# Causal linear attention: leaving out state work in the first and last chunk of each sequence, with the matching semaphore counts

A Trainium2 kernel in raw Bass, reviewed for correctness before it was run.

## The reference

~~~python
import numpy as np
import jax
import jax.numpy as jnp
def _softmax(x, axis=-1):
    return jax.nn.softmax(x, axis=axis)
def _gelu(x):
    return jax.nn.gelu(x, approximate=True)
def _silu(x):
    return jax.nn.silu(x)
def _sigmoid(x):
    return jax.nn.sigmoid(x)
def _layernorm(x, axis=-1, eps=1e-05):
    m = jnp.mean(x, axis=axis, keepdims=True)
    v = jnp.var(x, axis=axis, keepdims=True)
    return (x - m) / jnp.sqrt(v + eps)
def _scatter_add(tgt, idx, src, axis=0):
    return tgt.at[idx].add(src)
def _segment_sum(src, seg, n):
    return jax.ops.segment_sum(src, seg, n)
kernel_name = 'mk_sandwich_d1_jaxref_r4_bcf184'
def setup_inputs(seed: int=0):
    np.random.seed(seed)
    _w = jnp.asarray
    def _L0_attn_setup():
        import jax, jax.numpy as jnp
        import numpy as np
        EPS = 1e-06
        CHUNK = 128
        def elu_plus_one(x):
            return jax.nn.elu(x) + 1.0
        def causal_linear_attention(q, k, v):
            B, S, D = q.shape
            sq = elu_plus_one(q)
            sk = elu_plus_one(k)
            N = S // CHUNK
            sq_c = sq.reshape(B, N, CHUNK, D).transpose(1, 0, 2, 3)
            sk_c = sk.reshape(B, N, CHUNK, D).transpose(1, 0, 2, 3)
            v_c = v.reshape(B, N, CHUNK, D).transpose(1, 0, 2, 3)
            mask = jnp.tril(jnp.ones((CHUNK, CHUNK), dtype=q.dtype))
            def step(carry, inp):
                S_kv, z = carry
                sqi, ski, vi = inp
                A = jnp.einsum('bid,bjd->bij', sqi, ski) * mask
                num = jnp.einsum('bij,bje->bie', A, vi) + jnp.einsum('bid,bde->bie', sqi, S_kv)
                den = A.sum(-1) + jnp.einsum('bid,bd->bi', sqi, z)
                out = num / jnp.clip(den, EPS, None)[..., None]
                S_kv = S_kv + jnp.einsum('bcd,bce->bde', ski, vi)
                z = z + ski.sum(axis=1)
                return ((S_kv, z), out)
            init = (jnp.zeros((B, D, D), q.dtype), jnp.zeros((B, D), q.dtype))
            _, outs = jax.lax.scan(step, init, (sq_c, sk_c, v_c))
            return outs.transpose(1, 0, 2, 3).reshape(B, S, D)
        key = jax.random.key(seed)
        ks = jax.random.split(key, 8)
        B, S, D = (2, 512, 256)
        scale = 1.0 / np.sqrt(D)
        return {'hidden_states': jax.random.normal(ks[0], (B, S, D), jnp.float32), 'w_q': jax.random.normal(ks[1], (D, D), jnp.float32) * scale, 'w_k': jax.random.normal(ks[2], (D, D), jnp.float32) * scale, 'w_v': jax.random.normal(ks[3], (D, D), jnp.float32) * scale, 'w_o': jax.random.normal(ks[4], (D, D), jnp.float32) * scale, 'gate': jnp.zeros((1,), jnp.float32), 'memory': jax.random.uniform(ks[5], (D, D), jnp.float32) * 0.01, 'memory_norm': jax.random.uniform(ks[6], (D,), jnp.float32)}
    _L0_attn_in = _L0_attn_setup()
    def _L0_ffn_setup():
        import jax, jax.numpy as jnp
        import numpy as np
        B, T, H = (2, 512, 256)
        I = 1024
        HEADS = 4
        RET = 128
        NUM_EXPERTS = 1024
        NUM_KEYS = 64
        K = 8
        key = jax.random.key(seed)
        ks = jax.random.split(key, 7)
        return {'hidden_states': jax.random.normal(ks[0], (B, T, H), jnp.float32), 'W_up': jax.random.normal(ks[1], (I, H), jnp.float32) * 0.02, 'W_down': jax.random.normal(ks[2], (H, I), jnp.float32) * 0.02, 'W_q': jax.random.normal(ks[3], (HEADS * RET, H), jnp.float32) * 0.02, 'keys': jax.random.normal(ks[4], (HEADS, NUM_KEYS, 2, RET // 2), jnp.float32) * 0.02, 'down_embed': jax.random.normal(ks[5], (NUM_EXPERTS, H), jnp.float32) * 0.02, 'up_embed': jax.random.normal(ks[6], (NUM_EXPERTS, H), jnp.float32) * 0.02}
    _L0_ffn_in = _L0_ffn_setup()
    _d = {'L0_attn_hidden_states': _L0_attn_in['hidden_states'], 'L0_attn_w_q': _L0_attn_in['w_q'], 'L0_attn_w_k': _L0_attn_in['w_k'], 'L0_attn_w_v': _L0_attn_in['w_v'], 'L0_attn_w_o': _L0_attn_in['w_o'], 'L0_attn_gate': _L0_attn_in['gate'], 'L0_attn_memory': _L0_attn_in['memory'], 'L0_attn_memory_norm': _L0_attn_in['memory_norm'], 'L0_ffn_W_up': _L0_ffn_in['W_up'], 'L0_ffn_W_down': _L0_ffn_in['W_down'], 'L0_ffn_W_q': _L0_ffn_in['W_q'], 'L0_ffn_keys': _L0_ffn_in['keys'], 'L0_ffn_down_embed': _L0_ffn_in['down_embed'], 'L0_ffn_up_embed': _L0_ffn_in['up_embed']}
    _x0 = _d['L0_attn_hidden_states']
    _d['L0_attn_hidden_states'] = jax.random.normal(jax.random.fold_in(jax.random.key(seed), 1), (8, 2048, 256), dtype=_x0.dtype)
    del _x0
    return _d
def reference(L0_attn_hidden_states, L0_attn_w_q, L0_attn_w_k, L0_attn_w_v, L0_attn_w_o, L0_attn_gate, L0_attn_memory, L0_attn_memory_norm, L0_ffn_W_up, L0_ffn_W_down, L0_ffn_W_q, L0_ffn_keys, L0_ffn_down_embed, L0_ffn_up_embed):
    def _L0_attn_ref(hidden_states, w_q, w_k, w_v, w_o, gate, memory, memory_norm):
        import jax, jax.numpy as jnp
        import numpy as np
        EPS = 1e-06
        CHUNK = 128
        def elu_plus_one(x):
            return jax.nn.elu(x) + 1.0
        def causal_linear_attention(q, k, v):
            B, S, D = q.shape
            sq = elu_plus_one(q)
            sk = elu_plus_one(k)
            N = S // CHUNK
            sq_c = sq.reshape(B, N, CHUNK, D).transpose(1, 0, 2, 3)
            sk_c = sk.reshape(B, N, CHUNK, D).transpose(1, 0, 2, 3)
            v_c = v.reshape(B, N, CHUNK, D).transpose(1, 0, 2, 3)
            mask = jnp.tril(jnp.ones((CHUNK, CHUNK), dtype=q.dtype))
            def step(carry, inp):
                S_kv, z = carry
                sqi, ski, vi = inp
                A = jnp.einsum('bid,bjd->bij', sqi, ski) * mask
                num = jnp.einsum('bij,bje->bie', A, vi) + jnp.einsum('bid,bde->bie', sqi, S_kv)
                den = A.sum(-1) + jnp.einsum('bid,bd->bi', sqi, z)
                out = num / jnp.clip(den, EPS, None)[..., None]
                S_kv = S_kv + jnp.einsum('bcd,bce->bde', ski, vi)
                z = z + ski.sum(axis=1)
                return ((S_kv, z), out)
            init = (jnp.zeros((B, D, D), q.dtype), jnp.zeros((B, D), q.dtype))
            _, outs = jax.lax.scan(step, init, (sq_c, sk_c, v_c))
            return outs.transpose(1, 0, 2, 3).reshape(B, S, D)
        q = hidden_states @ w_q.T
        k = hidden_states @ w_k.T
        v = hidden_states @ w_v.T
        sigma_q = elu_plus_one(q)
        a_mem = sigma_q @ memory
        norm = jnp.clip(sigma_q @ memory_norm, EPS, None)[..., None]
        active = (memory_norm.sum() >= EPS).astype(q.dtype)
        memory_output = active * (a_mem / norm)
        local_output = causal_linear_attention(q, k, v)
        g = jax.nn.sigmoid(gate)
        output = g * memory_output + (1.0 - g) * local_output
        return output @ w_o.T
    def _L0_ffn_ref(hidden_states, W_up, W_down, W_q, keys, down_embed, up_embed):
        import jax, jax.numpy as jnp
        import numpy as np
        B, T, H = (2, 512, 256)
        I = 1024
        HEADS = 4
        RET = 128
        NUM_EXPERTS = 1024
        NUM_KEYS = 64
        K = 8
        b, t, hd = hidden_states.shape
        h, nk, _, n = keys.shape
        q = jnp.einsum('btd,ed->bte', hidden_states, W_q)
        q = q.reshape(b, t, 2, h, n).transpose(2, 0, 1, 3, 4)
        sim = jnp.einsum('pbthn,hkpn->pbthk', q, keys)
        scores_xy, idx_xy = jax.lax.top_k(sim, K)
        sx, sy = (scores_xy[0], scores_xy[1])
        ix, iy = (idx_xy[0], idx_xy[1])
        all_scores = (sx[..., :, None] + sy[..., None, :]).reshape(b, t, h, K * K)
        all_idx = (ix[..., :, None] * nk + iy[..., None, :]).reshape(b, t, h, K * K)
        scores, pk = jax.lax.top_k(all_scores, K)
        indices = jnp.take_along_axis(all_idx, pk, axis=-1)
        de = down_embed[indices]
        ue = up_embed[indices]
        w = jax.nn.silu(jnp.einsum('btd,bthkd->bthk', hidden_states, de) * jax.nn.softmax(scores, axis=-1))
        experts_states = jnp.einsum('bthk,bthkd->btd', w, ue)
        dense = jnp.einsum('bti,di->btd', jax.nn.silu(jnp.einsum('btd,id->bti', hidden_states, W_up)), W_down)
        return dense + experts_states
    x = L0_attn_hidden_states
    x = x + _layernorm(_L0_attn_ref(_layernorm(x, axis=-1), L0_attn_w_q, L0_attn_w_k, L0_attn_w_v, L0_attn_w_o, L0_attn_gate, L0_attn_memory, L0_attn_memory_norm), axis=-1)
    x = x + _layernorm(_L0_ffn_ref(_layernorm(x, axis=-1), L0_ffn_W_up, L0_ffn_W_down, L0_ffn_W_q, L0_ffn_keys, L0_ffn_down_embed, L0_ffn_up_embed), axis=-1)
    return x
_drawn_inputs = setup_inputs
def setup_inputs(seed=0):
    import zlib
    import numpy as np
    out = dict(_drawn_inputs(seed))
    spreads = {}
    factors = {'L0_attn_memory': 200.0,
     'L0_attn_memory_norm': 200.0,
     'L0_ffn_W_q': 62.196,
     'L0_ffn_keys': 60.825}
    for name, (base, spread) in spreads.items():
        noise = np.random.default_rng([zlib.crc32(name.encode()), seed]).standard_normal(out[name].shape)
        drawn = base * np.exp(spread * noise) if base else spread * noise
        out[name] = jnp.asarray(drawn.astype(out[name].dtype))
    for name, factor in factors.items():
        out[name] = (out[name] * factor).astype(out[name].dtype)
    return out
~~~

## The kernel before

This version passed the check below.

Parts that the change does not touch are left out, as marked.

~~~python
import concourse.bass as bass
from concourse import mybir
from contextlib import ExitStack
import math
def sandwich_kernel(nc, hidden, w_q, w_k, w_v, w_o, gate, memory, memory_norm,
                    W_up, W_down, W_rq, keys, down_embed, up_embed, out):
    fp32 = mybir.dt.float32
    ALU = mybir.AluOpType
    ACT = mybir.ActivationFunctionType
    AX = mybir.AxisListType
    BATCH, SEQ, D = hidden.shape
    P = 128
    DC = D // P
    DX = D + 2
    TILES = BATCH * SEQ // P
    CHUNKS = SEQ // P
    INNER = W_up.shape[0]
    IC = INNER // P
    HEADS, NKEYS, SIDES, KDIM = keys.shape
    GROUPS = SIDES * HEADS
    EXPERTS = down_embed.shape[0]
    EC = EXPERTS // P
    XIN = EXPERTS // NKEYS
    TOP = 8
    HALF = 512
    LAST_IN = EXPERTS - 1
    NEAR, WIDE = 2, 2
    FAR = TOP - NEAR
    NCAND = NEAR * TOP + FAR * WIDE
    LN_EPS = 1e-5
    EPS = 1e-6
    SLOTS = 4
    EPS_COL = math.sqrt(D * LN_EPS)
    CONSTS = 11
# ... lines 35 to 37 left out
    with ctx:
        def sb(name, shape, dt=fp32):
            return ctx.enter_context(nc.sbuf_tensor(name, shape, dt))
        def sem(name):
            return ctx.enter_context(nc.semaphore(name))
# ... lines 43 to 75 left out
        rden = sb("rden", [P, 2, 2])
        state = sb("state", [P, BATCH, DC, DX])
        scores = sb("scores", [P, GROUPS, NKEYS])
        top = sb("top", [P, 3, HEADS, TOP])
# ... lines 80 to 83 left out
        NC = HEADS * NCAND
# ... lines 85 to 109 left out
        banks = ctx.enter_context(nc.psum_tensor("banks", [P, 8, HALF], fp32))
        bank = [banks[:, n, :] for n in range(8)]
        t_ps = bank[0][:, 0:D]
        sk_ps = bank[0][:, D:2 * D]
        qk_ps = bank[1]
        y_ps = bank[4][:, 0:D]
        mem_ps = bank[2][:, 0:DX]
        ds_ps = banks[:, 1:3, 0:DX]
        den_ps = banks[:, 2:4, D]
        eqk = bank[1].rearrange("p (c n) -> p c n", n=P)
        at_ps = bank[1][:, 0:P]
        v_ps = bank[3][:, 0:D]
        num_ps = bank[3][:, 0:DX]
        sc_ps = bank[5]
        d_ps = (bank[6], bank[7])
# ... lines 125 to 135 left out
        s_passed = sem("waits_passed")
        s_mem_x = sem("memory_norm_in")
        s_x_loaded = sem("x_loaded")
        s_x_stats = sem("x_stats")
        s_x_moments = sem("x_moments")
        s_x_var_eps = sem("x_var_eps")
        s_x_rstd = sem("x_rstd")
        s_xn1_ready = sem("xn1_ready")
        s_xn1T_in_psum = sem("xn1T_in_psum")
        s_xn1T_ready = sem("xn1T_ready")
        s_qk_in_psum = sem("qk_in_psum")
        s_relu_qk_ready = sem("relu_qk_ready")
        s_exp_qk_ready = sem("exp_qk_ready")
        s_sigma_ready = sem("sigma_ready")
        s_v_in_psum = sem("v_in_psum")
        s_v_ready = sem("v_ready")
        s_sk_in_psum = sem("sk_in_psum")
        s_sk_ready = sem("sk_ready")
        s_scores_in_psum = sem("scores_in_psum")
        s_scores_masked = sem("scores_masked")
        s_mem_in_psum = sem("mem_in_psum")
        s_num_state_in_psum = sem("num_state_in_psum")
        s_num_in_psum = sem("num_in_psum")
        s_state_add_in_psum = sem("state_add_in_psum")
        s_state_ready = sem("state_ready")
        s_denominators = sem("denominators")
        s_denominators_inverted = sem("denominators_inverted")
        s_mix_memory_part = sem("mix_memory_part")
        s_mix_ready = sem("mix_ready")
        s_mix_var_eps = sem("mix_var_eps")
        s_mix_rstd = sem("mix_rstd")
        s_x_mid_ready = sem("x_mid_ready")
        s_x_mid_stats = sem("x_mid_stats")
        s_x_mid_moments = sem("x_mid_moments")
        s_x_mid_var_eps = sem("x_mid_var_eps")
        s_x_mid_rstd = sem("x_mid_rstd")
        s_xn2_ready = sem("xn2_ready")
        s_xn2T_in_psum = sem("xn2T_in_psum")
        s_xn2T_ready = sem("xn2T_ready")
        s_route_scores_in_psum = sem("route_scores_in_psum")
        s_route_scores_ready = sem("route_scores_ready")
        s_top_keys = sem("top_keys")
        s_candidates_ready = sem("candidates_ready")
# ... lines 179 to 225 left out
        s_head_3_prob_ready = sem("head_3_prob_ready")
        s_head_3_selected = sem("head_3_selected")
        s_head_3_weighed = sem("head_3_weighed")
        s_head_3_weights_ready = sem("head_3_weights_ready")
        s_state_zero = sem("state_zeroed")
        LN_X, LN_O, LN_M, LN_Y = range(4)
        def wait(eng, s, value, most=None):
            value = value if most is None else min(value, most)
            if value > 0:
                eng.wait_ge(s, value)
        def alone(eng):
            eng.sem_inc(s_passed, 1)
        STAGES = 8
        def pipeline(body):
            for step in range(TILES + STAGES - 1):
                body([t if 0 <= t < TILES else None for t in range(step, step - STAGES, -1)],
                     STAGES + SLOTS <= step < TILES)
        def seq_of(t):
            return t % BATCH
        def chunk_of(t):
            return t // BATCH
        def square_blocks(w):
            return [w[:, rc, dc * P:(dc + 1) * P] for dc in range(DC) for rc in range(DC)]
        def tall_blocks(w, dc, half):
            return [w[:, rc, dc * P:(dc + 1) * P] for rc in range(4 * half, 4 * half + 4)]
        def flat(wT):
            return wT.rearrange("p c n -> p (c n)")
        def head(x, h):
            return x[:, h, :, :].rearrange("p x y -> p (x y)")
        def per_head(x, width):
            return x.unsqueeze(2).broadcast_to([P, HEADS, width])
        turned = [(square_blocks(w_in), flat(wT[:, :, :]))
                  for w_in, wT in ((wo_in, woT), (mem_in, memT), (wq_in, wqT), (wk_in, wkT))]
        parts = [(dc, half, slice(half * HALF, (half + 1) * HALF)) for dc in range(DC) for half in range(2)]
        turned += [(tall_blocks(wup_in, dc, half), wupT[:, dc, cols]) for dc, half, cols in parts]
        turned += [(tall_blocks(de_in, dc, half), deT[:, dc, cols]) for dc, half, cols in parts]
        for pair in range(IC // 2):
            turned.append(([wdown_in[:, dc, ic * P:(ic + 1) * P] for ic in (2 * pair, 2 * pair + 1) for dc in range(DC)],
                           wdownT[:, 2 * pair:2 * pair + 2, :].rearrange("p c n -> p (c n)")))
        TURNED = len(turned)
        SET_GATE, SET_TURNED, SET_KEYS = 0, 1, 1 + TURNED
        SET_WVO, SET_MEM, SET_ROUTE = SET_KEYS + 1, SET_KEYS + 2, SET_KEYS + 3
        SET_ALL = SET_ROUTE + DC
        GATE_SUM, GATE_ALL = 1, 6
        CENT_WO, CENT_ALL = 2, 6
        ATT_LOADS, LOADS = 5, 3
        block = ctx.enter_context(nc.Block())
        @block.sync
        def _(sp):
# ... lines 275 to 286 left out
            def body(t, steady):
                if t[7] is not None:
                    sp.wait_ge(s_x_out_ready, t[7] + 1)
                    sp.dma_start(out_tiles[:, chunk_of(t[7]), seq_of(t[7]), :], x_out[:, :]).then_inc(s_x_stored, 16)
                if t[0] is not None:
                    wait(sp, s_x_loaded, 16 * t[0])
                    if not steady:
                        wait(sp, s_x_mid_ready, t[0] - 3)
                    sp.dma_start(x_in[:, t[0] % SLOTS, :], x_tiles[:, chunk_of(t[0]), seq_of(t[0]), :]).then_inc(s_x_loaded, 16)
            pipeline(body)
            sp.wait_ge(s_x_stored, 16 * TILES)
        @block.gpsimd
        def _(pool):
            nc.gpsimd.memset(ident[:, :], 0.0).then_inc(s_const, 1)
            nc.gpsimd.memset(causal[:, :], 1.0).then_inc(s_const, 1)
            nc.gpsimd.memset(minus_half[:, :], -0.5).then_inc(s_const, 1)
            nc.gpsimd.memset(ones_row[:, :], 1.0).then_inc(s_const, 1)
            nc.gpsimd.memset(v_one[:, D:DX], 1.0).then_inc(s_const, 1)
            nc.gpsimd.memset(mem_x[:, :, DX - 1:DX], 0.0).then_inc(s_const, 1)
            for b in range(BATCH):
                nc.gpsimd.memset(state[:, b, :, :], 0.0).then_inc(s_state_zero, 1)
            nc.gpsimd.memset(zero[:, :], 0.0).then_inc(s_const, 1)
            nc.gpsimd.memset(mix[:, D:], EPS_COL).then_inc(s_const, 1)
            nc.gpsimd.memset(y_sb[:, D:], EPS_COL).then_inc(s_const, 1)
            pool.wait_ge(s_const, CONSTS - 2)
            nc.gpsimd.affine_select(out=ident[:, :], in_=ident[:, :], compare_op=ALU.not_equal, fill=1.0, base=0,
                                    pattern=[[-1, P]], channel_multiplier=1).then_inc(s_const, 1)
            nc.gpsimd.affine_select(out=causal[:, :], in_=causal[:, :], compare_op=ALU.is_ge, fill=0.0, base=0,
# ... lines 315 to 331 left out
            def body(t, steady):
                if t[6] is not None:
                    pool.wait_ge(s_head_pairs_summed, 16 * (t[6] + 1))
                    pool.dma_start(wexp[:, HEADS - 1, :], wexp[:, 1, :], accum_op=ALU.add).then_inc(s_heads_summed, 16)
                if t[5] is not None:
                    pool.wait_ge(s_cand_exp_ready, t[5] + 1)
# ... lines 338 to 342 left out
                if t[5] is not None:
# ... lines 344 to 348 left out
                    pool.wait_ge(s_last_expert_weight, t[5] + 1)
                    nc.gpsimd.tensor_tensor(wexp[:, 0, LAST_IN:], wexp[:, 0, LAST_IN:], w_last[:, t[5] % 2:t[5] % 2 + 1], ALU.add).then_inc(s_last_expert_added, 1)
                if t[7] is not None:
                    pool.wait_ge(s_y_var_eps, t[7] + 1)
# ... lines 353 to 361 left out
                if t[5] is not None:
# ... lines 363 to 365 left out
                    pool.wait_ge(s_last_expert_added, t[5] + 1)
                    pool.dma_start(wexp[:, 1::2, :], wexp[:, 0::2, :], accum_op=ALU.add).then_inc(s_head_pairs_summed, 16)
                if t[4] is not None:
                    key_sums(1).then_inc(s_head_1_sums_ready, 1)
# ... lines 370 to 381 left out
            pipeline(body)
        @block.tensor
        def _(pe):
            pe.wait_ge(s_const, CONSTS)
            def setup_bank(n):
                wait(pe, s_set_sb, n - 7)
                return bank[n % 8]
            pe.wait_ge(s_gate_in, 16 * 2)
            nc.tensor.matmul(setup_bank(SET_GATE)[:, 0:1 + D], ones_row[:, :], row_in[:, :],
                             start=True, stop=True).then_inc(s_set_ps, 1)
            come = {0: (s_w_att, ATT_LOADS), 4: (s_w_up, 1), 4 + len(parts): (s_w_de, 1), 4 + 2 * len(parts): (s_w, LOADS)}
            for n, (blocks, _) in enumerate(turned):
# ... lines 394 to 399 left out
                for k, w in enumerate(blocks):
                    last = nc.tensor.transpose(b[:, k * P:(k + 1) * P], w, ident[:, :])
                last.then_inc(s_set_ps, 1)
            b = setup_bank(SET_KEYS)
            for side in range(SIDES):
                for h in range(HEADS):
                    g = side * HEADS + h
                    last = nc.tensor.transpose(b[0:KDIM, g * NKEYS:(g + 1) * NKEYS], keys_in[:, h, side, :],
                                               ident[0:NKEYS, 0:NKEYS])
            last.then_inc(s_set_ps, 1)
            pe.wait_ge(s_set_sb, SET_TURNED + 2)
            pe.wait_ge(s_cent, CENT_WO)
            for n, lhs in ((SET_WVO, wv_in), (SET_MEM, memT)):
                b = setup_bank(n)
                for dc in range(DC):
                    for mc in range(DC):
                        last = nc.tensor.matmul(b[:, dc * D:(dc + 1) * D], lhs[:, mc, dc * P:(dc + 1) * P], woT[:, mc, :],
                                                start=(mc == 0), stop=(mc == DC - 1))
                last.then_inc(s_set_ps, 1)
            pe.wait_ge(s_set_sb, SET_KEYS + 1)
            for dc in range(DC):
                b = setup_bank(SET_ROUTE + dc)
                for g in range(GROUPS):
                    last = nc.tensor.matmul(b[:, g * NKEYS:(g + 1) * NKEYS], wrq_in[:, g, dc * P:(dc + 1) * P],
                                            keysT[:, g, :], start=True, stop=True)
                last.then_inc(s_set_ps, 1)
            pe.wait_ge(s_mem_x, 16 * DC)
            pe.wait_ge(s_set_sb, SET_ALL)
            pe.wait_ge(s_cent, CENT_ALL)
            def product(out, chunks, lhs, rhs, start=True, stop=True):
                for c in range(chunks):
                    last = nc.tensor.matmul(out, lhs(c), rhs(c), start=(start and c == 0), stop=(stop and c == chunks - 1))
                return last
            def turn(dst, src):
                for c in range(DC):
                    last = nc.tensor.transpose(dst[:, c * P:(c + 1) * P], src[:, c * P:(c + 1) * P], ident[:, :])
                return last
            pe.wait_ge(s_state_zero, BATCH)
            def body(t, steady):
                if t[4] is not None:
                    pe.wait_ge(s_xn2T_ready, t[4] + 1)
                    product(sc_ps[:, :], DC, lambda c: xn2T[:, t[4] % 2, c, :], lambda c: route[:, c, :]).then_inc(s_route_scores_in_psum, 1)
                if t[3] is not None:
                    wait(pe, s_expert_weights_T_1_ready, t[3] - 2)
                    product(v_ps, DC, lambda c: xn1T[:, c, :], lambda c: wvo[:, c, :]).then_inc(s_v_in_psum, 1)
                if t[6] is not None:
                    pe.wait_ge(s_hidden_1_ready, t[6] + 1)
                    pe.wait_ge(s_hidden_0_ready, t[6] + 1)
                    if not steady:
                        wait(pe, s_y_ready, t[6])
                    product(y_ps, IC, lambda c: hT[:, t[6] % 2, c, :], lambda c: wdownT[:, c, :], stop=False).then_inc(s_y_hidden_in_psum, 1)
                if t[4] is not None:
                    wait(pe, s_head_3_selected, t[4])
                    product(d_ps[1], DC, lambda c: xn2T[:, t[4] % 2, c, :], lambda c: deT[:, c, HALF:]).then_inc(s_down_1_in_psum, 1)
                if t[3] is not None:
                    pe.wait_ge(s_sigma_ready, t[3] + 1)
                    product(at_ps, DC, lambda c: sig[:, t[3] % 2, DC + c, :], lambda c: sig[:, t[3] % 2, c, :]).then_inc(s_scores_in_psum, 1)
                    pe.wait_ge(s_v_ready, t[3] + 1)
                    product(num_ps, DC, lambda c: sig[:, t[3] % 2, c, :], lambda c: state[:, seq_of(t[3]), c, :], stop=False).then_inc(s_num_state_in_psum, 1)
                    wait(pe, s_hidden_0_ready, t[3] - 1)
                    product(mem_ps, DC, lambda c: sig[:, t[3] % 2, c, :], lambda c: mem_x[:, c, :]).then_inc(s_mem_in_psum, 1)
                    pe.wait_ge(s_v_ready, t[3] + 1)
                    pe.wait_ge(s_scores_masked, t[3] + 1)
                    nc.tensor.matmul(num_ps, at[:, :], v_one[:, :], start=False, stop=True).then_inc(s_num_in_psum, 1)
                    for c in range(DC):
                        last = nc.tensor.transpose(sk_ps[:, c * P:(c + 1) * P], sig[:, t[3] % 2, DC + c, :], ident[:, :])
                    last.then_inc(s_sk_in_psum, 1)
                if t[4] is not None:
                    product(d_ps[0], DC, lambda c: xn2T[:, t[4] % 2, c, :], lambda c: deT[:, c, 0:HALF]).then_inc(s_down_0_in_psum, 1)
                if t[2] is not None:
                    pe.wait_ge(s_xn1_ready, t[2] + 1)
                    wait(pe, s_sk_ready, t[2])
                    turn(t_ps, xn1).then_inc(s_xn1T_in_psum, 1)
                if t[3] is not None:
                    pe.wait_ge(s_sk_ready, t[3] + 1)
                    pe.wait_ge(s_mix_memory_part, t[3] + 1)
                    for c in range(DC):
                        last = nc.tensor.matmul(ds_ps[:, c, :], sk_nat[:, c * P:(c + 1) * P], v_one[:, :], start=True, stop=True)
                    last.then_inc(s_state_add_in_psum, 1)
                if t[6] is not None:
                    pe.wait_ge(s_expert_weights_T_0_ready, t[6] + 1)
                    pe.wait_ge(s_expert_weights_T_1_ready, t[6] + 1)
                    product(y_ps, EC, lambda c: gT[:, t[6] % 2, c, :], lambda c: ue[:, c, :], start=False).then_inc(s_y_in_psum, 1)
                if t[4] is not None:
                    wait(pe, s_state_ready, t[4] + 2, TILES)
                    for k in range(4):
                        ic = 4 + k
                        last = product(u_ps[1][:, k * P:(k + 1) * P], DC, lambda c: wupT[:, c, ic * P:(ic + 1) * P],
                                       lambda c: xn2T[:, t[4] % 2, c, :])
                    last.then_inc(s_up_1_in_psum, 1)
                    if not steady:
                        wait(pe, s_hidden_0_ready, t[4])
                    for k in range(4):
                        ic = k
                        last = product(u_ps[0][:, k * P:(k + 1) * P], DC, lambda c: wupT[:, c, ic * P:(ic + 1) * P],
                                       lambda c: xn2T[:, t[4] % 2, c, :])
                    last.then_inc(s_up_0_in_psum, 1)
                if t[5] is not None:
                    pe.wait_ge(s_heads_summed, 16 * (t[5] + 1))
                    for k in range(4):
                        e = k
                        last = nc.tensor.transpose(g_ps[0][:, k * P:(k + 1) * P], wexp[:, HEADS - 1, e * P:(e + 1) * P], ident[:, :])
                    last.then_inc(s_expert_weights_T_0_in_psum, 1)
                    for k in range(4):
                        e = 4 + k
                        last = nc.tensor.transpose(g_ps[1][:, k * P:(k + 1) * P], wexp[:, HEADS - 1, e * P:(e + 1) * P], ident[:, :])
                    last.then_inc(s_expert_weights_T_1_in_psum, 1)
                if t[3] is not None:
                    wait(pe, s_xn1T_ready, t[3] + 2, TILES)
                    pe.wait_ge(s_xn2_ready, t[3] + 1)
                    turn(t_ps, xn2).then_inc(s_xn2T_in_psum, 1)
                if t[2] is not None:
                    pe.wait_ge(s_xn1T_ready, t[2] + 1)
                    wait(pe, s_hidden_1_ready, t[2] - 1)
                    for side, w in enumerate((wqT, wkT)):
                        for ec in range(DC):
                            col = (side * DC + ec) * P
                            last = product(qk_ps[:, col:col + P], DC, lambda c: w[:, c, ec * P:(ec + 1) * P], lambda c: xn1T[:, c, :])
                    last.then_inc(s_qk_in_psum, 1)
            pipeline(body)
        @block.scalar
        def _(act):
            act.wait_ge(s_set_ps, SET_GATE + 1)
            nc.scalar.activation(gtmp[:, 0:1], bank[SET_GATE % 8][:, 0:1], ACT.Exp, scale=-1.0).then_inc(s_set_sb, 1)
            for n, (_, dst) in enumerate(turned):
                act.wait_ge(s_set_ps, SET_TURNED + n + 1)
                nc.scalar.copy(dst, bank[(SET_TURNED + n) % 8]).then_inc(s_set_sb, 1)
            act.wait_ge(s_set_ps, SET_KEYS + 1)
            nc.scalar.copy(keysT[:, :, :], bank[SET_KEYS % 8][0:KDIM, :].rearrange("p (g n) -> p g n", n=NKEYS)).then_inc(s_set_sb, 1)
            act.wait_ge(s_gate, GATE_ALL)
            act.wait_ge(s_set_ps, SET_WVO + 1)
# ... lines 531 to 534 left out
            for dc in range(DC):
                act.wait_ge(s_set_ps, SET_ROUTE + dc + 1)
                nc.scalar.copy(route[:, dc, :], bank[(SET_ROUTE + dc) % 8]).then_inc(s_set_sb, 1)
            def body(t, steady):
                if t[3] is not None:
                    act.wait_ge(s_qk_in_psum, t[3] + 1)
                    nc.scalar.activation(flat(rqk), qk_ps[:, :], ACT.Relu).then_inc(s_relu_qk_ready, 1)
                if t[5] is not None:
                    act.wait_ge(s_head_2_weighed, t[5] + 1)
                    nc.scalar.activation(wexp[:, 2, :], prob[:, 2, :], ACT.Silu).then_inc(s_head_2_weights_ready, 1)
                if t[4] is not None:
                    act.wait_ge(s_route_scores_in_psum, t[4] + 1)
                    nc.scalar.copy(flat(scores), sc_ps[:, :]).then_inc(s_route_scores_ready, 1)
                if t[5] is not None:
                    act.wait_ge(s_head_3_weighed, t[5] + 1)
                    nc.scalar.activation(wexp[:, 3, :], prob[:, 3, :], ACT.Silu).then_inc(s_head_3_weights_ready, 1)
                if t[3] is not None:
                    act.wait_ge(s_relu_qk_ready, t[3] + 1)
                    nc.scalar.activation(qk_ps[:, :], qk_ps[:, :], ACT.Exp).then_inc(s_exp_qk_ready, 1)
                    act.wait_ge(s_v_in_psum, t[3] + 1)
                    nc.scalar.copy(v_one[:, 0:D], v_ps).then_inc(s_v_ready, 1)
                if t[5] is not None:
                    act.wait_ge(s_up_0_in_psum, t[5] + 1)
                    nc.scalar.activation(flat(hT[:, t[5] % 2, 0:4, :]), u_ps[0][:, :], ACT.Silu).then_inc(s_hidden_0_ready, 1)
                if t[4] is not None:
                    act.wait_ge(s_differences_ready, t[4] + 1)
                    nc.scalar.activation(cdif[:, :, :], cdif[:, :, :], ACT.Exp).then_inc(s_cand_exp_ready, 1)
                if t[3] is not None:
                    act.wait_ge(s_sk_in_psum, t[3] + 1)
                    nc.scalar.copy(sk_nat[:, :], sk_ps).then_inc(s_sk_ready, 1)
                    act.wait_ge(s_denominators_inverted, t[3] + 1)
                    nc.scalar.activation(mix[:, 0:D], mem_ps[:, 0:D], ACT.Copy, scale=rden[:, t[3] % 2, 0:1]).then_inc(s_mix_memory_part, 1)
                if t[4] is not None:
                    act.wait_ge(s_head_0_sums_ready, t[4] + 1)
                    act.wait_ge(s_neg_max_ready, t[4] + 1)
                    nc.scalar.activation(prob[:, 0, :], head(sums, 0), ACT.Exp, bias=neg_max[:, t[4] % 2, 0:1]).then_inc(s_head_0_prob_ready, 1)
                if t[3] is not None:
                    act.wait_ge(s_mix_ready, t[3] + 1)
                    nc.scalar.activation(mix_sq[:, :], mix[:, :], ACT.Square, scale=D ** -0.5,
                                         accum_out=var_eps[:, LN_O, t[3] % 2:t[3] % 2 + 1]).then_inc(s_mix_var_eps, 1)
                if t[4] is not None:
                    act.wait_ge(s_head_1_sums_ready, t[4] + 1)
                    nc.scalar.activation(prob[:, 1, :], head(sums, 1), ACT.Exp, bias=neg_max[:, t[4] % 2, 1:2]).then_inc(s_head_1_prob_ready, 1)
                    act.wait_ge(s_head_2_sums_ready, t[4] + 1)
                    nc.scalar.activation(prob[:, 2, :], head(sums, 2), ACT.Exp, bias=neg_max[:, t[4] % 2, 2:3]).then_inc(s_head_2_prob_ready, 1)
                    act.wait_ge(s_head_3_sums_ready, t[4] + 1)
                    nc.scalar.activation(prob[:, 3, :], head(sums, 3), ACT.Exp, bias=neg_max[:, t[4] % 2, 3:4]).then_inc(s_head_3_prob_ready, 1)
                if t[6] is not None:
                    act.wait_ge(s_y_in_psum, t[6] + 1)
                    if not steady:
                        wait(act, s_x_out_ready, t[6])
                    nc.scalar.copy(y_sb[:, 0:D], y_ps).then_inc(s_y_ready, 1)
                if t[2] is not None:
                    act.wait_ge(s_xn1T_in_psum, t[2] + 1)
                    nc.scalar.copy(flat(xn1T), t_ps).then_inc(s_xn1T_ready, 1)
                if t[4] is not None:
                    act.wait_ge(s_up_1_in_psum, t[4] + 1)
                    nc.scalar.activation(flat(hT[:, t[4] % 2, 4:8, :]), u_ps[1][:, :], ACT.Silu).then_inc(s_hidden_1_ready, 1)
                    wait(act, s_head_pairs_summed, 16 * t[4])
                    act.wait_ge(s_head_0_weighed, t[4] + 1)
                    nc.scalar.activation(wexp[:, 0, :], prob[:, 0, :], ACT.Silu).then_inc(s_head_0_weights_ready, 1)
# ... lines 596 to 599 left out
                if t[5] is not None:
                    act.wait_ge(s_expert_weights_T_0_in_psum, t[5] + 1)
                    nc.scalar.copy(flat(gT[:, t[5] % 2, 0:4, :]), g_ps[0][:, :]).then_inc(s_expert_weights_T_0_ready, 1)
                if t[4] is not None:
                    act.wait_ge(s_last_down_ready, t[4] + 1)
# ... lines 605 to 607 left out
                if t[3] is not None:
                    act.wait_ge(s_xn2T_in_psum, t[3] + 1)
                    nc.scalar.copy(flat(xn2T[:, t[3] % 2, :, :]), t_ps).then_inc(s_xn2T_ready, 1)
                if t[5] is not None:
                    act.wait_ge(s_expert_weights_T_1_in_psum, t[5] + 1)
                    nc.scalar.copy(flat(gT[:, t[5] % 2, 4:8, :]), g_ps[1][:, :]).then_inc(s_expert_weights_T_1_ready, 1)
                if t[4] is not None:
                    act.wait_ge(s_head_1_weighed, t[4] + 1)
# ... lines 616 to 618 left out
        def _(dve):
            dve.wait_ge(s_set_sb, SET_GATE + 1)
            nc.vector.reduce_sum(gtmp[:, 2:3], bank[SET_GATE % 8][:, 1:1 + D], axis=AX.X).then_inc(s_gate, 1)
            nc.vector.tensor_scalar(gtmp[:, 1:2], gtmp[:, 0:1], 1.0, None, ALU.add).then_inc(s_gate, 1)
            dve.wait_ge(s_gate, 2)
            nc.vector.reciprocal(gtmp[:, 0:1], gtmp[:, 1:2]).then_inc(s_gate, 1)
            nc.vector.tensor_scalar(gtmp[:, 3:4], gtmp[:, 2:3], EPS, None, ALU.is_ge).then_inc(s_gate, 1)
            dve.wait_ge(s_gate, 4)
            nc.vector.tensor_tensor(gates[:, 0:1], gtmp[:, 0:1], gtmp[:, 3:4], ALU.mult).then_inc(s_gate, 1)
            nc.vector.tensor_scalar(gates[:, 1:2], gtmp[:, 0:1], -1.0, 1.0, ALU.mult, ALU.add).then_inc(s_gate, 1)
            def centre(w, at0, done):
                chunks = w.shape[1]
# ... lines 631 to 633 left out
                nc.vector.scalar_tensor_tensor(w, rows.unsqueeze(2).broadcast_to([P, chunks, D]), -1.0 / D, w,
                                               ALU.mult, ALU.add).then_inc(s_cent, 1)
            dve.wait_ge(s_set_sb, SET_TURNED + 1)
            centre(woT, 0, CENT_WO)
# ... lines 638 to 641 left out
            dve.wait_ge(s_const, CONSTS)
            dve.wait_ge(s_state_zero, BATCH)
            def normed(dst, src, n, m):
                return nc.vector.tensor_scalar(dst, src, mv[:, n, m, 0:1], rstd[:, n, m:m + 1], ALU.subtract, ALU.mult)
            def body(t, steady):
# ... lines 647 to 654 left out
                if t[2] is not None:
                    dve.wait_ge(s_x_rstd, t[2] + 1)
                    if not steady:
                        wait(dve, s_xn1T_in_psum, t[2])
                    normed(xn1[:, :], x_in[:, t[2] % SLOTS, :], LN_X, t[2] % 2).then_inc(s_xn1_ready, 1)
                if t[4] is not None:
                    dve.wait_ge(s_x_mid_moments, t[4] + 1)
                    nc.vector.tensor_scalar(var_eps[:, LN_M, t[4] % 2:t[4] % 2 + 1], mv[:, LN_M, t[4] % 2, 1:2], LN_EPS, None, ALU.add).then_inc(s_x_mid_var_eps, 1)
                if t[5] is not None:
                    dve.wait_ge(s_head_2_sums_ready, t[5] + 1)
# ... lines 665 to 688 left out
                if t[7] is not None:
                    wait(dve, s_x_stored, 16 * t[7])
                    dve.wait_ge(s_y_rstd, t[7] + 1)
                    nc.vector.scalar_tensor_tensor(x_out[:, :], y_sb[:, 0:D], rstd[:, LN_Y, t[7] % 2:t[7] % 2 + 1], x_mid[:, t[7] % SLOTS, :],
                                                   ALU.mult, ALU.add).then_inc(s_x_out_ready, 1)
                if t[4] is not None:
                    dve.wait_ge(s_route_scores_ready, t[4] + 1)
# ... lines 696 to 700 left out
                if t[3] is not None:
                    dve.wait_ge(s_exp_qk_ready, t[3] + 1)
                    nc.vector.scalar_tensor_tensor(sig[:, t[3] % 2, :, :], eqk, 1.0, rqk[:, :, :], ALU.min, ALU.add).then_inc(s_sigma_ready, 1)
                if t[1] is not None:
                    dve.wait_ge(s_x_loaded, 16 * (t[1] + 1))
# ... lines 706 to 713 left out
                if t[3] is not None:
                    dve.wait_ge(s_scores_in_psum, t[3] + 1)
                    nc.vector.tensor_tensor(at[:, :], at_ps, causal[:, :], ALU.mult).then_inc(s_scores_masked, 1)
                    dve.wait_ge(s_mem_in_psum, t[3] + 1)
                    dve.wait_ge(s_num_in_psum, t[3] + 1)
                    nc.vector.tensor_scalar(dens[:, t[3] % 2, :], den_ps, EPS, None, ALU.max).then_inc(s_denominators, 1)
                if t[4] is not None:
# ... lines 721 to 723 left out
                    dve.wait_ge(s_denominators, t[3] + 1)
                    nc.vector.reciprocal(rden[:, t[3] % 2, :], dens[:, t[3] % 2, :]).then_inc(s_denominators_inverted, 1)
                if t[1] is not None:
                    dve.wait_ge(s_x_moments, t[1] + 1)
                    nc.vector.tensor_scalar(var_eps[:, LN_X, t[1] % 2:t[1] % 2 + 1], mv[:, LN_X, t[1] % 2, 1:2], LN_EPS, None, ALU.add).then_inc(s_x_var_eps, 1)
                if t[4] is not None:
                    dve.wait_ge(s_cand_exp_ready, t[4] + 1)
                    nc.vector.reduce_sum(zsum[:, t[4] % 2, :], cdif[:, :, NCAND:], axis=AX.X).then_inc(s_softmax_sums, 1)
                    dve.wait_ge(s_softmax_sums, t[4] + 1)
                    nc.vector.reciprocal(rz[:, t[4] % 2, :], zsum[:, t[4] % 2, :]).then_inc(s_softmax_inverses, 1)
                if t[3] is not None:
                    dve.wait_ge(s_mix_memory_part, t[3] + 1)
                    nc.vector.scalar_tensor_tensor(mix[:, 0:D], num_ps[:, 0:D], rden[:, t[3] % 2, 1:2], mix[:, 0:D],
                                                   ALU.mult, ALU.add).then_inc(s_mix_ready, 1)
                if t[4] is not None:
                    dve.wait_ge(s_head_0_sums_ready, t[4] + 1)
                    dve.wait_ge(s_down_0_in_psum, t[4] + 1)
                    dve.wait_ge(s_best_ready, t[4] + 1)
                    nc.vector.scalar_tensor_tensor(picked[:, 0, :], head(sums, 0), best[:, 0, TOP - 1:TOP], down,
                                                   ALU.is_ge, ALU.mult).then_inc(s_head_0_selected, 1)
                if t[3] is not None:
                    dve.wait_ge(s_state_add_in_psum, t[3] + 1)
                    nc.vector.tensor_tensor(state[:, seq_of(t[3]), :, :], state[:, seq_of(t[3]), :, :], ds_ps, ALU.add).then_inc(s_state_ready, 1)
                if t[4] is not None:
                    dve.wait_ge(s_head_1_sums_ready, t[4] + 1)
                    nc.vector.scalar_tensor_tensor(picked[:, 1, :], head(sums, 1), best[:, 1, TOP - 1:TOP], down,
                                                   ALU.is_ge, ALU.mult).then_inc(s_head_1_selected, 1)
                if t[3] is not None:
                    dve.wait_ge(s_mix_rstd, t[3] + 1)
                    nc.vector.scalar_tensor_tensor(x_mid[:, t[3] % SLOTS, :], mix[:, 0:D], rstd[:, LN_O, t[3] % 2:t[3] % 2 + 1],
                                                   x_in[:, t[3] % SLOTS, :], ALU.mult, ALU.add).then_inc(s_x_mid_ready, 1)
                if t[4] is not None:
                    dve.wait_ge(s_head_0_prob_ready, t[4] + 1)
                    dve.wait_ge(s_softmax_inverses, t[4] + 1)
                    dve.wait_ge(s_head_0_selected, t[4] + 1)
                    nc.vector.scalar_tensor_tensor(prob[:, 0, :], picked[:, 0, :], rz[:, t[4] % 2, 0:1], prob[:, 0, :],
                                                   ALU.mult, ALU.mult).then_inc(s_head_0_weighed, 1)
            pipeline(body)
_INS = ["L0_attn_hidden_states", "L0_attn_w_q", "L0_attn_w_k", "L0_attn_w_v", "L0_attn_w_o", "L0_attn_gate",
        "L0_attn_memory", "L0_attn_memory_norm", "L0_ffn_W_up", "L0_ffn_W_down", "L0_ffn_W_q", "L0_ffn_keys",
        "L0_ffn_down_embed", "L0_ffn_up_embed"]
def kernel(**inputs):
    import numpy as _np
    import concourse.bacc as _bacc
    from concourse.bass_utils import run_bass_kernel_spmd as _run
    nc = _bacc.Bacc("TRN2", target_bir_lowering=False, num_devices=1)
    arrays, args = {}, []
    for name in _INS:
        a = _np.ascontiguousarray(inputs[name])
        arrays[f"in_{name}_dram"] = a
        args.append(nc.dram_tensor(f"in_{name}_dram", a.shape, mybir.dt.from_np(a.dtype), kind="ExternalInput").ap())
    shape = inputs["L0_attn_hidden_states"].shape
    args.append(nc.dram_tensor("out_0_dram", shape, mybir.dt.float32, kind="ExternalOutput").ap())
# ... lines 777 to 780 left out
~~~

## The change

The running state is zero for the first chunk of every sequence, and nothing reads the state update of the last chunk. The change drops the state product for tiles below `BATCH`. It also drops the key transpose, its copy, the state-increment matmul and the state add for the last `BATCH` tiles. `KEPT = TILES - BATCH` caps the waits on the semaphores that now stop early, and the numerator matmul opens its own accumulation group where no state product precedes it.

~~~diff
--- before.py
+++ after.py
@@ -153,9 +153,8 @@
         s_sk_ready = sem("sk_ready")
         s_scores_in_psum = sem("scores_in_psum")
         s_scores_masked = sem("scores_masked")
         s_mem_in_psum = sem("mem_in_psum")
-        s_num_state_in_psum = sem("num_state_in_psum")
         s_num_in_psum = sem("num_in_psum")
         s_state_add_in_psum = sem("state_add_in_psum")
         s_state_ready = sem("state_ready")
         s_denominators = sem("denominators")
@@ -243,8 +242,9 @@
         def seq_of(t):
             return t % BATCH
         def chunk_of(t):
             return t // BATCH
+        KEPT = TILES - BATCH
         def square_blocks(w):
             return [w[:, rc, dc * P:(dc + 1) * P] for dc in range(DC) for rc in range(DC)]
         def tall_blocks(w, dc, half):
             return [w[:, rc, dc * P:(dc + 1) * P] for rc in range(4 * half, 4 * half + 4)]
@@ -454,35 +454,38 @@
                 if t[3] is not None:
                     pe.wait_ge(s_sigma_ready, t[3] + 1)
                     product(at_ps, DC, lambda c: sig[:, t[3] % 2, DC + c, :], lambda c: sig[:, t[3] % 2, c, :]).then_inc(s_scores_in_psum, 1)
                     pe.wait_ge(s_v_ready, t[3] + 1)
-                    product(num_ps, DC, lambda c: sig[:, t[3] % 2, c, :], lambda c: state[:, seq_of(t[3]), c, :], stop=False).then_inc(s_num_state_in_psum, 1)
+                    if t[3] >= BATCH:
+                        product(num_ps, DC, lambda c: sig[:, t[3] % 2, c, :], lambda c: state[:, seq_of(t[3]), c, :], stop=False)
                     wait(pe, s_hidden_0_ready, t[3] - 1)
                     product(mem_ps, DC, lambda c: sig[:, t[3] % 2, c, :], lambda c: mem_x[:, c, :]).then_inc(s_mem_in_psum, 1)
                     pe.wait_ge(s_v_ready, t[3] + 1)
                     pe.wait_ge(s_scores_masked, t[3] + 1)
-                    nc.tensor.matmul(num_ps, at[:, :], v_one[:, :], start=False, stop=True).then_inc(s_num_in_psum, 1)
-                    for c in range(DC):
-                        last = nc.tensor.transpose(sk_ps[:, c * P:(c + 1) * P], sig[:, t[3] % 2, DC + c, :], ident[:, :])
-                    last.then_inc(s_sk_in_psum, 1)
+                    nc.tensor.matmul(num_ps, at[:, :], v_one[:, :], start=t[3] < BATCH, stop=True).then_inc(s_num_in_psum, 1)
+                    if t[3] < KEPT:
+                        for c in range(DC):
+                            last = nc.tensor.transpose(sk_ps[:, c * P:(c + 1) * P], sig[:, t[3] % 2, DC + c, :], ident[:, :])
+                        last.then_inc(s_sk_in_psum, 1)
                 if t[4] is not None:
                     product(d_ps[0], DC, lambda c: xn2T[:, t[4] % 2, c, :], lambda c: deT[:, c, 0:HALF]).then_inc(s_down_0_in_psum, 1)
                 if t[2] is not None:
                     pe.wait_ge(s_xn1_ready, t[2] + 1)
-                    wait(pe, s_sk_ready, t[2])
+                    wait(pe, s_sk_ready, t[2], KEPT)
                     turn(t_ps, xn1).then_inc(s_xn1T_in_psum, 1)
                 if t[3] is not None:
-                    pe.wait_ge(s_sk_ready, t[3] + 1)
                     pe.wait_ge(s_mix_memory_part, t[3] + 1)
-                    for c in range(DC):
-                        last = nc.tensor.matmul(ds_ps[:, c, :], sk_nat[:, c * P:(c + 1) * P], v_one[:, :], start=True, stop=True)
-                    last.then_inc(s_state_add_in_psum, 1)
+                    if t[3] < KEPT:
+                        pe.wait_ge(s_sk_ready, t[3] + 1)
+                        for c in range(DC):
+                            last = nc.tensor.matmul(ds_ps[:, c, :], sk_nat[:, c * P:(c + 1) * P], v_one[:, :], start=True, stop=True)
+                        last.then_inc(s_state_add_in_psum, 1)
                 if t[6] is not None:
                     pe.wait_ge(s_expert_weights_T_0_ready, t[6] + 1)
                     pe.wait_ge(s_expert_weights_T_1_ready, t[6] + 1)
                     product(y_ps, EC, lambda c: gT[:, t[6] % 2, c, :], lambda c: ue[:, c, :], start=False).then_inc(s_y_in_psum, 1)
                 if t[4] is not None:
-                    wait(pe, s_state_ready, t[4] + 2, TILES)
+                    wait(pe, s_state_ready, t[4] + 2, KEPT)
                     for k in range(4):
                         ic = 4 + k
                         last = product(u_ps[1][:, k * P:(k + 1) * P], DC, lambda c: wupT[:, c, ic * P:(ic + 1) * P],
                                        lambda c: xn2T[:, t[4] % 2, c, :])
@@ -559,10 +562,11 @@
                 if t[4] is not None:
                     act.wait_ge(s_differences_ready, t[4] + 1)
                     nc.scalar.activation(cdif[:, :, :], cdif[:, :, :], ACT.Exp).then_inc(s_cand_exp_ready, 1)
                 if t[3] is not None:
-                    act.wait_ge(s_sk_in_psum, t[3] + 1)
-                    nc.scalar.copy(sk_nat[:, :], sk_ps).then_inc(s_sk_ready, 1)
+                    if t[3] < KEPT:
+                        act.wait_ge(s_sk_in_psum, t[3] + 1)
+                        nc.scalar.copy(sk_nat[:, :], sk_ps).then_inc(s_sk_ready, 1)
                     act.wait_ge(s_denominators_inverted, t[3] + 1)
                     nc.scalar.activation(mix[:, 0:D], mem_ps[:, 0:D], ACT.Copy, scale=rden[:, t[3] % 2, 0:1]).then_inc(s_mix_memory_part, 1)
                 if t[4] is not None:
                     act.wait_ge(s_head_0_sums_ready, t[4] + 1)
@@ -741,10 +745,11 @@
                     dve.wait_ge(s_best_ready, t[4] + 1)
                     nc.vector.scalar_tensor_tensor(picked[:, 0, :], head(sums, 0), best[:, 0, TOP - 1:TOP], down,
                                                    ALU.is_ge, ALU.mult).then_inc(s_head_0_selected, 1)
                 if t[3] is not None:
-                    dve.wait_ge(s_state_add_in_psum, t[3] + 1)
-                    nc.vector.tensor_tensor(state[:, seq_of(t[3]), :, :], state[:, seq_of(t[3]), :, :], ds_ps, ALU.add).then_inc(s_state_ready, 1)
+                    if t[3] < KEPT:
+                        dve.wait_ge(s_state_add_in_psum, t[3] + 1)
+                        nc.vector.tensor_tensor(state[:, seq_of(t[3]), :, :], state[:, seq_of(t[3]), :, :], ds_ps, ALU.add).then_inc(s_state_ready, 1)
                 if t[4] is not None:
                     dve.wait_ge(s_head_1_sums_ready, t[4] + 1)
                     nc.vector.scalar_tensor_tensor(picked[:, 1, :], head(sums, 1), best[:, 1, TOP - 1:TOP], down,
                                                    ALU.is_ge, ALU.mult).then_inc(s_head_1_selected, 1)
~~~

## The check

The check is the build for the chip, then a run in the instruction-level simulator with its race detector on. The run must end, and the outputs must be finite and agree with the reference within bounds. The ways it can end:

A. it passes
B. a data race: two accesses to the same memory (SBUF, PSUM or DRAM) that nothing orders, a PSUM bank conflict among them
C. a semaphore race: a wait that different increments can meet, or an increment or clear that is not ordered with a wait and can change what the wait sees
D. deadlock or hang: instructions wait on each other for ever, whether the build finds the cycle, the simulator stops, or the run times out
E. NaN or inf turns up in an output or on the way
F. wrong values: finite, but they differ from the reference by more than the check allows
G. a read of memory that was never written or still holds another tile's data, or an access out of bounds
H. the build refuses the kernel: no space, an operand or instruction that the hardware rules do not allow, or a check of the builder such as low-precision accumulation
I. the chip stops the program with an error

## The review, before the run

Sizes: `BATCH` = 8, `TILES` = 128, `KEPT` = 120. Tile `t[k]` is `step - k`, and `steady` covers steps 12 to 127. Tiles 120 to 127 reach `t[3]` at steps 123 to 130, so five of these steps (123 to 127) run with `steady` true.

**Values.** State is zeroed, and `seq_of(t) = t % BATCH`, so tiles 0 to 7 are chunk 0 and the skipped product would add zero. Tiles 120 to 127 are chunk 15, so no later tile reads their update. `start=t[3] < BATCH` opens the group in bank 3 with the full `DX` width, denominator column included. This fits the start rule on the Trainium skill's "PSUM — Partial Sum Buffer" page. For later tiles `product(..., stop=False)` still starts the group. Safe.

**Counts.** `s_sk_in_psum`, `s_sk_ready`, `s_state_add_in_psum` and `s_state_ready` each end at 120. The waits are `t[3] + 1` under `t[3] < KEPT`, or capped by `KEPT`. At `t[4]` = 118 the state wait is 120 and is met by tile 119. State reads of tile T need tile T-8, and the previous step's wait already gave count T, or 120. No hang among the lines shown. No shown line waits on `s_num_state_in_psum`.

**PSUM without the state wait.**
- Bank 1: `u_ps[1]` follows PE's wait on `s_scores_masked`. Safe.
- Bank 2: the readers of `mem_ps` end before `s_mix_memory_part`, which is still awaited unconditionally. Safe.
- Bank 0: `t_ps` is covered by `s_xn2T_ready` and the capped `s_sk_ready`. Safe.
- Bank 3: the wait in front of `v_ps` suggests that `g_ps[1]` sits here. DVE reads `num_ps` for `s_mix_ready`, and PE overwrites the bank later in the same step. The old `s_state_ready` wait covered that read, because DVE adds state after the mix. For tiles 120 and up the order must come from `s_heads_summed`, through Pool's wait on the mix variance. It holds if Pool takes `mix_rstd` at `t[3]`, before the next step's DMA. That is likely, but the lines are not shown.

**SBUF.** `sig`, `at`, `v_one`, `sk_nat`, `mix` and `xn1T` are still ordered by `s_qk_in_psum`, `s_scores_in_psum`, `s_v_in_psum` and `s_denominators_inverted`. `xn2` is ordered through the route scores.

**`xn1` deserves the least trust.** It is a single buffer. PE reads it in `turn(t_ps, xn1)` and DVE rewrites it one step later. The explicit guard is `if not steady: wait(dve, s_xn1T_in_psum, t[2])`, so in steady steps some other wait must imply it.

In the old code `dve.wait_ge(s_state_add_in_psum, t[3] + 1)` implied it: PE issues that matmul after the `xn1` transpose of the same step. The change removes this wait from step 123 on, while the guard stays off until step 128.

Take step 124. DVE writes `xn1` for tile 122; PE read tile 121 in step 123. In step 123 DVE's last direct wait on PE is `s_down_0_in_psum`, and that product comes just before the transpose. `s_mix_rstd`, `s_head_1_sums_ready` and `s_head_0_prob_ready` lead back to ACT work that precedes ACT's `y_ps` copy and `xn1T` copy. They prove nothing about the transpose. Steps 125 to 127 are the same.

The remaining way out is `s_x_rstd`. It would carry the order only if Pool computes it after waiting on ACT's tail of the previous step, for example after `s_last_expert_weight` or `s_y_var_eps`. DVE needs that rstd at the very start of its step, and `s_x_var_eps` is ready in the middle of the step before, so an earlier place on Pool is more likely.

If so, the write and the read are unordered. Values would probably still be right in time order, but a race detector would report them. The engines run unsynchronised except through semaphores, as the skill's "Trainium Architecture — The Big Picture" says.

Chances: A 33, B 58, C 2, D 3, E 0.5, F 1, G 1, H 1, I 0.5.

Forecast: B

## The result

The version failed with a data race.

~~~text
RaceCondition: Single-core race (core 0)
WRITE(xn1) without proper synchronization with prior op READ(xn1) which is PE instruction #8549, but this WRITE is only synchronized with PE instructions through #8548.
Prior Instruction I-16568 :  PE Matmult wait:S[sk_ready]>=120 out=[dt.float32@banks_set:[[4096, 128], [1, 128]]] in=[dt.float32@ident_set:[[128, 128], [1, 128]], dt.float32@xn1_set:[[256, 128], [1, 128]]] start_tensor_calc=True stop_tensor_calc=True is_transpose=True tile_size=(128, 128) tile_position=(0, 0) 
Current Instruction I-34178 : DVE TensorScalarPtr wait:S[x_rstd]>=123 out=[dt.float32@xn1_set:[[256, 128], [1, 256]]] in=[dt.float32@x_in_set+512:[[1024, 128], [1, 256]], dt.float32@mv_set:[[16, 128], [1, 1]], dt.float32@rstd_set:[[8, 128], [1, 1]]] op0=AluOpType.subtract reverse0=False op1=AluOpType.mult reverse1=False apply_transpose=False is_tensor_scalar_addr=False is_scalar_tensor_tensor=False is_tensor_tensor_scan=False negate_second_output=False  update:S[xn1_ready]++1
  Fi
~~~

## The repair

A later version passed the same check. Against the failing version:

~~~diff
--- before.py
+++ after.py
@@ -654,18 +654,19 @@
                 if t[5] is not None:
                     nc.vector.tensor_tensor(cmask[:, :, :], cand_out, per_head(best[:, :, TOP - 1], NCAND), ALU.is_ge).then_inc(s_cand_mask_ready, 1)
                 if t[4] is not None:
                     dve.wait_ge(s_x_mid_stats, t[4] + 1)
                     nc.vector.bn_aggr(mv[:, LN_M, t[4] % 2, :], stats[:, LN_M, t[4] % 2, :]).then_inc(s_x_mid_moments, 1)
                 if t[2] is not None:
                     dve.wait_ge(s_x_rstd, t[2] + 1)
                     if not steady:
                         wait(dve, s_xn1T_in_psum, t[2])
+                    wait(dve, s_xn1T_in_psum, t[2])
                     normed(xn1[:, :], x_in[:, t[2] % SLOTS, :], LN_X, t[2] % 2).then_inc(s_xn1_ready, 1)
                 if t[4] is not None:
                     dve.wait_ge(s_x_mid_moments, t[4] + 1)
                     nc.vector.tensor_scalar(var_eps[:, LN_M, t[4] % 2:t[4] % 2 + 1], mv[:, LN_M, t[4] % 2, 1:2], LN_EPS, None, ALU.add).then_inc(s_x_mid_var_eps, 1)
                 if t[5] is not None:
                     dve.wait_ge(s_head_2_sums_ready, t[5] + 1)
                     if not steady:
                         dve.wait_ge(s_head_0_weighed, t[5] + 1)
                     nc.vector.scalar_tensor_tensor(picked[:, 0, :], head(sums, 2), best[:, 2, TOP - 1:TOP], down,
~~~

## Why

The fault is a write-after-read on `xn1`, a single buffer. PE reads it in `turn(t_ps, xn1)`. DVE rewrites it one step later in `normed(xn1[:, :], ...)`. The direct guard is conditional:

`if not steady: wait(dve, s_xn1T_in_psum, t[2])`

`steady` holds for steps 12 to 127. In those steps the order had to follow from some other wait of DVE, on PE or through another engine.

Before the change that wait was `dve.wait_ge(s_state_add_in_psum, t[3] + 1)`. In PE's code the state-increment matmuls come after the `xn1` transposes of the same step. Passing the wait therefore proved that the transposes were done. The change puts the wait under `if t[3] < KEPT:`, with `KEPT` = 128 - 8 = 120.

The trips count out as follows.

- Step 122: `t[3]` = 119, so the wait for 120 is still there. It covers the transpose of tile 120, and DVE's write for tile 121 in step 123 is safe.
- Step 123: `t[3]` = 120, so the wait is gone. PE transposes tile 121. Its wait is `min(121, 120)`, which matches `sk_ready>=120` in the report.
- Step 124: `steady` is still true, so the guard is off. DVE writes `xn1` for tile 122 after `x_rstd>=123`, as reported.

Tile 120's transpose also carries `sk_ready>=120`, but step 122's wait orders it. The reported read is therefore tile 121's.

DVE's last direct wait on PE in step 123 is `s_down_0_in_psum`. That product stands just ahead of the transposes in PE's code. This fits "only synchronized with PE instructions through #8548" against a read at #8549.

Of the later waits, `s_mix_rstd` and `s_head_0_prob_ready` lead back, as far as the code is printed, to ACT work that precedes ACT's copy into `xn1T`. The detector's bound shows that `s_x_rstd` and the omitted lines do not supply the order either. The writes for tiles 123 to 125 in steps 125 to 127 have the same gap by the code. From step 128 the guard is on again.

The repair is one line, an unconditional `wait(dve, s_xn1T_in_psum, t[2])` in front of the write. At `t[2]` = 122 it asks for 122 increments, which means the transposes of tiles 0 to 121 are complete. The increment sits on the last of the two transposes of each tile. This is the missing order itself, so it cures the race and does not merely silence the check.

It adds no cycle. PE's transpose of tile 121 needs `s_xn1_ready` 122 and `s_sk_ready` 120, and both are produced earlier in DVE's and ACT's code. The run passed.

The old conditional wait just above is now redundant. Nothing else in the change was touched, so the skipped state product, the `start=t[3] < BATCH` flag and the waits capped by `KEPT` passed as they stood.

Keeping the old guard and adding the wait in steps 124 to 127 alone would also fit the evidence (not run). The evidence does not settle where `s_x_rstd` is produced, whether #8548 is the last matmul of that product or a wait instruction, or what the cut-off end of the message said.

## On a chip

Yes, it could: DVE may overwrite `xn1` while PE is still transposing tile 121, so some of tile 122's values would silently enter tile 121's projections. That rests on the code and on the Trainium skill's page "Trainium Architecture — The Big Picture", which calls unsynchronised concurrent access by engines a real hazard. No run shown says whether the timing would ever let the two meet.

## The review in hindsight

The review forecast B and named the buffer, the engines and the step. The deciding step was: "The change removes this wait from step 123 on, while the guard stays off until step 128." It treated the `s_state_add_in_psum` wait, removed from step 123 on, as a guarantee for more than the data it names. It then asked which PE work that wait had proved finished, and compared the range of the guard with the range of the removal. Its example, DVE writing tile 122 in step 124 against PE's read of tile 121, is the pair in the report.

The doubt it kept open, an order through `s_x_rstd`, depended on lines left out, and the run closed it.

One line states an inference as a fact, without harm. The line on bank 1 places `u_ps[1]` there, although the assignment of `u_ps` is not printed; PE's wait on `s_hidden_1_ready` before the `qk_ps` product suggests the same place. The later version passed with that part unchanged.

## What to carry to other kernels

When a change makes an instruction and its wait conditional, list every earlier instruction of the signalling engine that the wait also proved complete, and every buffer whose reuse relied on it. Pay special attention to guards that are switched off in a steady phase, because another wait must stand in for them. Compare the exact trips where the wait disappears with the trips where the explicit guard is off: here steps 123 to 130 lost the wait, the guard was off through step 127, and the writes in steps 124 to 127 had neither. Correct counts and no deadlock do not show that a single buffer is still ordered.
